# A change to a kernel

A Trainium2 kernel in raw Bass. Each change is traced through the code before it is run; then its result is given, and at the end why.

## The inputs

The reference program's inputs, by name, type and shape:

~~~text
x: float32 [2, 1024, 256]
ctx_1024: float32 [2, 77, 256]
mask_BxS2_bk0: bool [2, 77]
mask_Bx1xS2_if1: int32 [2, 1, 77]
L0_xattn_g1: float32 [256]
L0_xattn_b1: float32 [256]
L0_xattn_g2: float32 [256]
L0_xattn_b2: float32 [256]
L0_xattn_Wq: float32 [256, 1024]
L0_xattn_Wkv: float32 [256, 2048]
L0_xattn_Wout: float32 [1024, 256]
L0_ffn_gate_w: float32 [8, 256]
L0_ffn_expert_bias: float32 [8]
L0_ffn_w_up: float32 [8, 352, 256]
L0_ffn_w_down: float32 [8, 256, 352]
L0_ffn_shared_w_up: float32 [352, 256]
L0_ffn_shared_w_down: float32 [256, 352]
L1_xattn_Wq: float32 [256, 256]
L1_xattn_Wk: float32 [256, 256]
L1_xattn_Wv: float32 [256, 256]
L1_xattn_Wo: float32 [256, 256]
L1_ffn_w_gate: float32 [768, 256]
L1_ffn_w_up: float32 [768, 256]
L1_ffn_w_down: float32 [256, 768]
~~~

## The kernel

This version passes the check below. Parts that the changes do not touch are left out, as marked.

~~~python
from contextlib import ExitStack
import concourse.bass as bass
from concourse import mybir
ALU = mybir.AluOpType
ACT = mybir.ActivationFunctionType
AX = mybir.AxisListType
F32 = mybir.dt.float32
F32R = mybir.dt.float32r
BF16 = mybir.dt.bfloat16
I32 = mybir.dt.int32
U8 = mybir.dt.uint8
RMAX = bass.bass_isa.ReduceOp.max
ds = bass.ds
P = 128
B = 2
S = 1024
C = 77
CP = C + 1
D = 256
KT = D // P
NT = B * S // P
TB = 512
NTB = B * S // TB
EPS = 1e-5
MASKED = -1e30
# ... lines 26 to 37 stand in the diff
    with ExitStack() as stack:
        al = Alloc(nc, stack, "load")
        x_in = al.sem("x_in")
        ident_zero = al.sem("ident_zero")
        block = stack.enter_context(nc.Block())
        @block.sync
        def _(sp):
# ... lines 45 to 50 left out
        def _(pool):
# ... lines 52 to 55 left out
def norm_phase(nc, tag, x, ident, yt, yh, yl, twice=None):
    with ExitStack() as stack:
        al = Alloc(nc, stack, tag)
# ... lines 59 to 77 left out
        if twice:
# ... lines 79 to 82 left out
            ct = al.sb("ct", [P, KT, B, CP])
            pct = al.ps("pct", [P, KT, B, CP])
        block = stack.enter_context(nc.Block())
        rounds = 2 if twice else 1
        G = NT // 2
        if twice:
            @block.sync
            def _(sp):
# ... lines 91 to 94 left out
        def _(dve):
            nc.vector.memset(eps[:, :], EPS).then_inc(eps_set, 1)
            def moments(src, rows, n, first, count, done):
                with dve.Fori(0, count) as t:
                    nc.vector.bn_stats(stats[0:rows, ds(t + first, 1), :], src[0:rows, ds(t, 1), :]).then_inc(stats_done, 1)
# ... lines 100 to 104 left out
                nc.vector.reciprocal(r, r).then_inc(rstd_done, 1)
                dve.wait_ge(rstd_done, n)
            def normalise(dst, src, rows, first, count):
                with dve.Fori(0, count) as t:
                    nc.vector.tensor_scalar(dst[0:rows, ds(t, 1), :], src[0:rows, ds(t, 1), :],
                                            mv[0:rows, ds(t + first, 1), 0:1], rstd[0:rows, ds(t + first, 1)],
                                            ALU.subtract, ALU.mult).then_inc(y_done, 1)
            moments(x, P, 1, 0, NT, 0)
            normalise(y, x, P, 0, NT)
            if twice:
                dve.wait_ge(par_in, 32)
                moments(c_in, C, 2, NT, B, NT)
                normalise(cn, c_in, C, NT, B)
# ... lines 118 to 120 left out
                normalise(y, y, P, 0, NT)
            if yh is not None:
                with dve.Fori(0, G) as g:
# ... lines 124 to 127 left out
                    nc.vector.tensor_tensor(yl[:, :, ds(g * 2 * P, 2 * P)], part,
                                            f32(yh[:, :, :])[:, :, ds(g * 2 * P, 2 * P)], ALU.subtract)
# ... lines 130 to 135 left out
        def _(act):
# ... lines 137 to 151 left out
            with act.Fori(0, G // 4) as q:
                for i in range(4):
                    act.wait_ge(turned, q * 4 + i + 1)
                    for k in range(KT):
                        dst = yt[:, k:k + 1, ds((q * 4 + i) * 2 * P, 2 * P)]
# ... lines 157 to 159 left out
                        else:
                            nc.scalar.activation(dst, ptr[i][:, k:k + 1, :], ACT.Copy).then_inc(yt_done, 1)
        @block.tensor
        def _(pe):
# ... lines 164 to 180 left out
H0, DH = 16, 64
INNER = H0 * DH
NKT = S // P + 1
def value_phase(nc, wkv, yh, yl, ctx_h, ctx_l, v_dram):
    with ExitStack() as stack:
        al = Alloc(nc, stack, "val")
# ... lines 187 to 199 left out
        block = stack.enter_context(nc.Block())
        TILES = NT + B
        @block.sync
        def _(sp):
# ... lines 204 to 217 left out
        def _(dve):
# ... lines 219 to 221 left out
            nc.vector.tensor_tensor(wl[:, :, :], raw[:, :, :], f32(wh[:, :, :]), ALU.subtract).then_inc(w_split, 1)
# ... lines 223 to 232 left out
        def _(act):
            with act.Fori(0, NT // 2) as g:
                for i in range(2):
                    act.wait_ge(mm_done, g * 2)
                    col = (g * 2 + i) * P
                    nc.scalar.activation(zs[i][:, 0, :, :], f32(yh[:, :, :])[:, :, ds(col, P)], ACT.Copy)
                    nc.scalar.activation(zs[i][:, 1, :, :], f32(yl[:, :, :])[:, :, ds(col, P)], ACT.Copy).then_inc(z_ready, 1)
                for i in range(2):
                    act.wait_ge(mm_done, g * 2 + i + 1)
                    act.wait_ge(stored[i], g * 16)
                    nc.scalar.activation(vs[i][:, TB:2 * TB], pv[i][1][:, :], ACT.Copy).then_inc(v_act, 1)
            for b in range(B):
                act.wait_ge(mm_done, NT + b + 1)
                act.wait_ge(stored[b], NT // 2 * 16)
                nc.scalar.activation(vs[b][0:C, TB:2 * TB], pv[b][1][0:C, :], ACT.Copy).then_inc(v_act, 1)
        @block.tensor
        def _(pe):
            pe.wait_ge(w_split, 2)
            def tile(i, rows, high, low):
                for n in range(2):
                    cols = slice(n * TB, (n + 1) * TB)
                    parts = [(z, w, k) for k in range(KT) for z, w in ((high, wh), (high, wl), (low, wh))]
                    for m, (z, w, k) in enumerate(parts):
                        last = pe.matmul(pv[i][n][0:rows, :], z(k), w[:, k, cols],
# ... lines 257 to 263 left out
                    tile(i, P, lambda k: zs[i][:, 0, k, :], lambda k: zs[i][:, 1, k, :])
            pe.wait_ge(v_act, NT)
            pe.wait_ge(v_dve, NT)
            for b in range(B):
                tile(b, C, lambda k: ctx_h[:, k, b, 0:C], lambda k: ctx_l[:, k, b, 0:C])
# ... lines 269 to 291 stand in the diff
    JOBS = len(flat)
    first_job = [sum(len(s) for u in plan[:j] for s in u) for j in range(UNITS)]
# ... lines 294 to 302 stand in the diff
        wh = al.sb("wh", [P, KT, 2, P], F32R)
# ... lines 304 to 316 stand in the diff
        ones = al.sb("ones", [P, DH])
        onesr = al.sb("onesr", [P, P], F32R)
        mx = al.sb("mx", [P, 8, 3])
        negmax = al.sb("negmax", [P, 8])
        maxrow = al.sb("maxrow", [8, P], F32R)
        mrow_u = al.sb("mrow_u", [1, B, C], U8)
        mcol_u = al.sb("mcol_u", [P, B], U8)
        mrow = al.sb("mrow", [1, B, 4, CP], F32R)
# ... lines 325 to 327 left out
        side = [al.ps(f"side{i}", [P, TB]) for i in range(SIDE_BANKS)]
        par_in = al.sem("par_in")
        wo_in = al.sem("wo_in")
        mask_in = al.sem("mask_in")
        init_pool = al.sem("init_pool")
        init_dve = al.sem("init_dve")
        wh_done = al.sem("wh_done")
        wl_done = al.sem("wl_done")
# ... lines 336 to 341 stand in the diff
        exp_done = al.sem("exp_done")
# ... lines 343 to 348 stand in the diff
        HALF = slice(0, DH)
        LOWER = slice(DH, P)
        rows_of = (HALF, LOWER)
        @block.sync
        def _(sp):
            for s, w in ((0, wq), (1, wkv)):
                src = w[:, 0:INNER].rearrange("(k p) n -> p k n", p=P)
                sp.dma_start(wraw[:, :, s, 0:INNER], src).then_inc(par_in, 16)
                sp.dma_start(wraw[:, :, s, INNER:INNER + P], src[:, :, INNER - P:INNER]).then_inc(par_in, 16)
            sp.dma_start(mrow_u[:, :, :], mask.rearrange("(o b) s -> o b s", o=1)).then_inc(mask_in, 16)
            sp.dma_start(mcol_u[0:C, :], mask_cols).then_inc(mask_in, 16)
            def load_values(b, pair):
                rows = v_dram[b * (NKT - 1):(b + 1) * (NKT - 1), :, ds(pair * P, P)]
                sp.dma_start(v[b][:, 0:NKT - 1, :], rows.rearrange("t p n -> p t n")).then_inc(v_in[b], 16)
                sp.dma_start(v[b][0:C, NKT - 1, :], v_dram[NT + b, 0:C, ds(pair * P, P)]).then_inc(v_in[b], 16)
            def row_of_maxima(n, slot):
                sp.wait_ge(side_done, n + 1)
# ... lines 366 to 381 stand in the diff
            with sp.Fori(0, PAIRS - 1) as p:
# ... lines 383 to 388 stand in the diff
                for h in range(2):
                    nc.gpsimd.memset(f32(q2[s][h][:, :]), 0.0)
                    nc.gpsimd.memset(f32(k2[s][h][:, :]), 0.0)
            nc.gpsimd.memset(acc[1][:, :, :], 1.0)
            nc.gpsimd.memset(ones[:, :], 1.0)
            nc.gpsimd.memset(wo[:, 0, :], 0.0).then_inc(init_pool, 1)
            pool.sem_inc(acc_done, PSLOTS)
            with pool.Fori(0, PAIRS) as p:
# ... lines 397 to 403 stand in the diff
                        pool.wait_ge(exp_done, n + 1 + 2)
                        slot = probs[(j * NKT + t) % PSLOTS]
                        if t == 1:
                            nc.gpsimd.tensor_tensor(a[:, :, :], probs[(j * NKT) % PSLOTS][:, :, :], slot[:, :, :],
                                                    ALU.add).then_inc(acc_done, 2)
                        else:
                            pool.wait_ge(acc_done, n + PSLOTS)
                            nc.gpsimd.tensor_tensor(a[0:rows, :, :], a[0:rows, :, :], slot[0:rows, :, :],
                                                    ALU.add).then_inc(acc_done, 1)
# ... lines 413 to 452 stand in the diff
                        act.wait_ge(pv_done, g + 1)
                        act.wait_ge(acc_done, g + 1)
                        src = sc[(j * NKT + t) % 2][0:rows, :, :]
                        dst = probs[(j * NKT + t) % PSLOTS][0:rows, :, :]
                        if t < NKT - 1:
# ... lines 458 to 473 stand in the diff
            nc.vector.memset(f32(onesr[:, :]), 1.0)
            nc.vector.memset(f32(mrow[:, :, :, :]), MASKED)
            nc.vector.memset(o_raw[:, :], 0.0).then_inc(init_dve, 1)
            dve.wait_ge(mask_in, 32)
            dve.wait_ge(init_dve, 1)
            for i in range(4):
                nc.vector.tensor_scalar(mrow[:, :, i, 0:C], mrow_u[:, :, :], 1.0, -MASKED, ALU.subtract, ALU.mult)
            nc.vector.tensor_scalar(mcol[0:C, :], mcol_u[0:C, :], 1.0, -MASKED, ALU.subtract,
                                    ALU.mult).then_inc(init_dve, 1)
            dve.wait_ge(init_pool, 1)
            for s in range(2):
                for h in range(2):
                    last = nc.vector.memset(f32(k2[s][h][DH:DH + 1, :]), 1.0)
            last.then_inc(init_dve, 1)
            def weights(n, p):
                dve.wait_ge(wh_done, n)
                for s in range(2):
                    last = nc.vector.scalar_tensor_tensor(
# ... lines 492 to 498 stand in the diff
                    nc.vector.tensor_reduce(mx[:, i // 2, i % 2:i % 2 + 1], bank[:, :], AX.X,
                                            ALU.max).then_inc(side_done, 1)
                elif kind == "cmax":
                    nc.vector.tensor_reduce(mx[:, 4 * i:4 * i + 4, 2],
# ... lines 503 to 542 stand in the diff
                    u = p * UNITS + j
                    was = (j - 1) % UNITS
# ... lines 545 to 562 stand in the diff
            pe.wait_ge(init_pool, 1)
            pe.wait_ge(init_dve, 3)
            pe.wait_ge(wl_done, 1)
            PARTS = ((wh, yh, ctx_h), (wh, yl, ctx_l), (wl, yh, ctx_h))
            def job(kind, i, slot, unit, kslot, pslot, units):
                bank = side[slot]
                b = unit // 2
                if kind in "qk":
                    s = 0 if kind == "q" else 1
                    m = 0
                    w = CP if kind == "k" and i == 2 else TB
                    for k in range(KT):
                        for wt, lat, con in PARTS:
                            if w == CP:
                                rhs = con[:, k, b, :]
                            else:
                                at = b * S + (unit % 2 if kind == "q" else i) * TB
                                rhs = lat[:, k, at:at + TB]
                            last = pe.matmul(bank[:, 0:w], wt[:, k, s, :], rhs, start=(m == 0), stop=(m == 5))
                            m += 1
                elif kind == "max":
                    h, tile = i // 8, (i // 2) % 4
                    last = pe.matmul(bank[:, :], q1[unit % 2][h][:, tile * P:(tile + 1) * P],
                                     k1[kslot][h][:, (i % 2) * TB:(i % 2 + 1) * TB], start=True, stop=True)
                elif kind == "cmax":
                    pe.matmul(bank[:, 0:4 * CP], onesr[0:1, :], mrow[0:1, b, :, :].rearrange("o t c -> o (t c)"),
                              start=True, stop=True, skip_group_check=True)
                    for tile in range(4):
                        last = pe.matmul(bank[:, tile * CP:(tile + 1) * CP],
                                         q1[unit % 2][i][:, tile * P:(tile + 1) * P], k1[kslot][i][:, S:S + CP],
                                         start=False, stop=True, skip_group_check=True)
                elif kind == "turn":
                    pe.wait_ge(negmax_done, units)
                    last = pe.transpose(bank[0:8, 0:P], negmax[:, :], ident[:, :])
                elif kind == "sum":
                    pe.wait_ge(acc_done, units * NKT + PSLOTS)
# ... lines 599 to 605 stand in the diff
                                         wo[:, ds(pslot, 1), :], start=(tile == 0), stop=True, skip_group_check=True)
                return last
            def scores(j, t):
                rows = P if t < NKT - 1 else CP - 1
                dst = sc[(j * NKT + t) % 2]
                for h in range(2):
                    for m, (kk, qq) in enumerate(((k1, q1), (k2, q2))):
                        last = pe.matmul(dst[0:rows, h, :], kk[j // 2][h][:, t * P:t * P + rows], qq[j % 2][h][:, :],
                                         start=(m == 0), stop=(m == 1))
                last.then_inc(sc_ready, 1)
            def values(j, t):
                rows = P if t < NKT - 1 else C
                pr = probs[(j * NKT + t) % PSLOTS]
                for h in range(2):
                    last = pe.matmul(po[rows_of[h], :], v[j // 2][0:rows, t, rows_of[h]], pr[0:rows, h, :],
                                     start=(t == 0), stop=(t == NKT - 1), skip_group_check=True)
                last.then_inc(pv_done, 1)
            for n, (kind, i) in enumerate(prologue):
# ... lines 624 to 630 stand in the diff
            with pe.Fori(0, PAIRS) as p:
                n = 0
                for j in range(UNITS):
                    u = p * UNITS + j
                    def scores_of(t):
                        g = u * NKT + t
                        pe.wait_ge(exp_done, g + 1)
                        scores(j, t)
                    pe.wait_ge(row_in, u * 32 + 32)
                    scores_of(0)
                    for t in range(NKT):
# ... lines 642 to 648 stand in the diff
                                unit = i
                                if j == 2:
                                    pe.wait_ge(wl_done, p + 2)
                            elif kind == "k":
                                unit = 2 * ((j // 2 + 1) % 2)
# ... lines 654 to 660 stand in the diff
                                pslot, units = (j - 1) % 2, u
                            elif kind == "out":
                                pslot, units = (p if j == 0 else p + 1), u
                            job(kind, i, n % SIDE_BANKS, unit, kslot, pslot, units).then_inc(side_ready, 1)
# ... lines 665 to 676 stand in the diff
E = 8
HID = 352
HT = (HID + P - 1) // P
HR = [min(P, HID - i * P) for i in range(HT)]
LOW_ROW = 32
def experts_phase(nc, gate_w, bias, w_up, w_down, s_up, s_down, rank_c, pick_c, yt, yh, yl, x, ident):
    with ExitStack() as stack:
        al = Alloc(nc, stack, "moe")
# ... lines 685 to 738 left out
        block = stack.enter_context(nc.Block())
        @block.sync
        def _(sp):
            for dst, src in ((gate_raw[:, :, :], gate_w.rearrange("(k p) e -> p k e", p=P)),
                             (bias_row[:, :], bias.rearrange("(o e) -> o e", o=1)),
                             (rank[:, :], rank_c), (pick_raw[:, :, :], pick_c)):
                sp.dma_start(dst, src).then_inc(gate_in, 16)
# ... lines 746 to 754 left out
        def _(pool):
# ... lines 756 to 761 left out
        def _(act):
            for i in range(NTB):
                act.wait_ge(logit_ready, i + 1)
                nc.scalar.activation(logits[:, i * TB:(i + 1) * TB], pg[i][0:E, :], ACT.Copy).then_inc(logit_done, 1)
# ... lines 766 to 768 left out
            for k in range(KT):
                nc.scalar.activation(up[:, k, :, :], up_raw[:, k, :, :], ACT.Copy).then_inc(cast_up, 1)
            for i in range(NTB):
                act.wait_ge(wturned, i + 1)
                nc.scalar.activation(wrow[0:E, i * TB:(i + 1) * TB], pg[i][0:E, :], ACT.Copy).then_inc(w_high, 1)
            with act.Fori(0, NTB) as tb:
                for pos in range(E + 1):
                    e = pos - 1
                    for i in range(HT):
# ... lines 778 to 780 left out
                        dst = s_hidden if pos == 0 else hidden[e % 2]
                        nc.scalar.activation(dst[0:HR[i], i, :], pup[i][0:HR[i], :], ACT.Relu).then_inc(relu_done, 1)
        @block.vector
        def _(dve):
            steps = 0
            def link(instruction):
# ... lines 787 to 789 left out
                dve.wait_ge(chain, steps)
# ... lines 791 to 793 left out
            nc.vector.tensor_tensor(gate_l[:, :, :], gate_raw[:, :, :], f32(gate_h[:, :, :]),
                                    ALU.subtract).then_inc(gate_split, 1)
            dve.wait_ge(sh_in, 16 * (HT + 1))
            link(nc.vector.tensor_copy(sup_h[:, :, :], sup_raw[:, :, :]))
            nc.vector.tensor_tensor(sup_l[:, :, :], sup_raw[:, :, :], f32(sup_h[:, :, :]),
                                    ALU.subtract).then_inc(sh_split, 1)
# ... lines 800 to 819 left out
            nc.vector.tensor_tensor(weight[:, :, :], weight[:, :, :], score[:, :, :], ALU.mult).then_inc(chosen, 1)
            for i in range(NTB):
                dve.wait_ge(w_high, i + 1)
                cols = slice(i * TB, (i + 1) * TB)
                nc.vector.tensor_tensor(wrow[LOW_ROW:LOW_ROW + E, cols], pg[i][0:E, :], f32(wrow[0:E, cols]),
                                        ALU.subtract).then_inc(w_low, 1)
            def weigh(tb, e):
                dve.wait_ge(bc_ready, tb * E + (e + 1))
                dve.wait_ge(up_ready, tb * ((E + 1) * HT) + e * HT)
                nc.vector.tensor_tensor(routed[e % 2][:, :, :], yt[:, :, ds(tb * TB, TB)],
                                        pw[e % 2][:, :].unsqueeze(1).to_broadcast([P, KT, TB]),
                                        ALU.mult).then_inc(in_ready, 1)
            def square(tb, pos):
# ... lines 833 to 835 left out
                nc.vector.tensor_tensor(t[0:HR[2], 2, :], t[0:HR[2], 2, :], t[0:HR[2], 2, :],
                                        ALU.mult).then_inc(sq_done, 1)
            with dve.Fori(0, NTB) as tb:
# ... lines 839 to 844 left out
                for i in range(2):
                    dst = x[:, ds(tb * 4 + 2 * i, 2), :].rearrange("p t d -> p (t d)")
# ... lines 847 to 849 left out
        def _(pe):
# ... lines 851 to 875 left out
            def upward(tb, pos):
                if pos:
                    pe.wait_ge(in_ready, tb * E + pos)
                for i in range(HT):
                    cols = slice(i * P, i * P + HR[i])
# ... lines 881 to 918 left out
def narrow_attention_phase(nc, ctx_dram, mask, wq, wk, wv, wo, head_c, vw_dram, yh, yl, x, ident):
    with ExitStack() as stack:
        al = Alloc(nc, stack, "nar")
# ... lines 922 to 960 left out
        norm_done = al.sem("norm_done")
# ... lines 962 to 969 left out
        def _(sp):
# ... lines 971 to 984 left out
        def _(pool):
            with pool.Fori(0, B) as b:
                for i in range(TILES):
# ... lines 988 to 990 left out
                    nc.gpsimd.tensor_tensor(p[:, :, :], p[:, :, :],
                                            tot[i % 2][:, :].unsqueeze(2).to_broadcast([P, H1, C]),
                                            ALU.mult).then_inc(norm_done, 1)
        @block.scalar
        def _(act):
            act.wait_ge(ct_turned, 1)
            nc.scalar.activation(ct[:, :, :, :], ps[:, 0, 0:KT * B * C].rearrange("p (k b c) -> p k b c", k=KT, b=B),
                                 ACT.Copy).then_inc(ct_done, 1)
            for i in range(4):
                dst = (kt, vt)[i // 2]
                act.wait_ge(kv_ready, i + 1)
                nc.scalar.activation(dst[:, i % 2, :, :], ps[:, i, 0:B * C].rearrange("p (b c) -> p b c", b=B),
                                     ACT.Copy).then_inc(kv_done, 1)
            for n in range(B * H1):
                act.wait_ge(vw_ready, n + 1)
                nc.scalar.activation(vw[0:C, n // H1, n % H1, :], ptr[0:C, n % 3, 0:2, :].rearrange("p a b -> p (a b)"),
                                     ACT.Copy).then_inc(vw_done, 1)
            with act.Fori(0, B) as b:
# ... lines 1009 to 1012 left out
                def turn(i):
# ... lines 1014 to 1018 left out
                    nc.scalar.activation(prt[i % 2][0:LAST_C, NC - 1, :], ptr[0:LAST_C, 2, NC - 9, :],
                                         ACT.Copy).then_inc(prt_done, 1)
# ... lines 1021 to 1027 left out
        def _(dve):
            steps = 0
            def link(instruction):
# ... lines 1031 to 1033 left out
                dve.wait_ge(prep, steps)
# ... lines 1035 to 1050 left out
            with dve.Fori(0, B) as b:
                def finish(i):
                    n = b * TILES + i
                    dve.wait_ge(exp_done, n + 1)
                    dve.wait_ge(norm_done, b * TILES + max(i - 1, 0))
                    nc.vector.tensor_reduce(tot[i % 2][:, :], pr[i % 2][:, :, :], AX.X, ALU.add).then_inc(tot_done, 1)
                    dve.wait_ge(tot_done, n + 1)
                    nc.vector.reciprocal(tot[i % 2][:, :], tot[i % 2][:, :]).then_inc(inv_done, 1)
                def add(i):
                    n = b * TILES + i
                    dve.wait_ge(o_ready, n + 1)
                    dst = x[:, ds(n, 1), :].rearrange("p o d -> p (o d)")
                    nc.vector.tensor_tensor(dst, po[:, 0:D], dst, ALU.add).then_inc(x_done, 1)
                for i in range(TILES + LAG):
                    if i < TILES:
# ... lines 1066 to 1072 left out
                        nc.vector.tensor_tensor(
                            pr[i % 2][:, :, :].rearrange("p (g h) c -> p g h c", g=4), s,
                            top[i % 2][:, :].rearrange("p (g h) -> p g h", g=4).unsqueeze(3).to_broadcast([P, 4, HG, C]),
                            ALU.subtract).then_inc(sub_done, 1)
# ... lines 1077 to 1080 left out
        def _(pe):
# ... lines 1082 to 1106 left out
            with pe.Fori(0, B) as b:
# ... lines 1108 to 1124 left out
                def turn(i):
                    pe.wait_ge(norm_done, b * TILES + (i + 1))
                    pe.wait_ge(prt_done, b * TILES + i)
                    flat = pr[i % 2][:, :, :].rearrange("p h c -> p (h c)")
# ... lines 1129 to 1156 left out
def quantised_ffn_phase(nc, w_gate, w_up, w_down, yt, xh, xl, x, ident, out):
    with ExitStack() as stack:
        al = Alloc(nc, stack, "ffn")
# ... lines 1160 to 1204 left out
        def _(sp):
# ... lines 1206 to 1209 left out
            for b in range(B):
                dst = out[b].rearrange("(h t p) d -> h p t d", p=P, h=2)
                for h in range(2):
                    n = 2 * b + h
                    sp.wait_ge(y_done, 2 * (n + 1))
                    sp.dma_start(dst[h], x[:, 4 * n:4 * n + 4, :]).then_inc(stored, 16)
            sp.wait_ge(stored, 64)
        @block.gpsimd
        def _(pool):
# ... lines 1219 to 1222 left out
        def _(act):
            done = 0
            for n, (dst, count) in enumerate(((wt_h[0], 3), (wt_h[1], 3), (wd, 3))):
                for i in range(count):
                    done += 1
                    act.wait_ge(w_turned, done)
                    src = pm[(done - 1) % 8]
# ... lines 1230 to 1264 left out
            for n in range(NTB):
                cols = slice(n * TB, (n + 1) * TB)
# ... lines 1267 to 1269 left out
        def _(dve):
            steps = 0
            def link(instruction):
# ... lines 1273 to 1275 left out
                dve.wait_ge(chain, steps)
            def make_scale(n, times=None):
# ... lines 1278 to 1283 left out
                if times is None:
                    nc.vector.reciprocal(r, s).then_inc(scaled, 1)
                else:
                    link(nc.vector.reciprocal(r, s))
                    nc.vector.tensor_scalar(r, r, other, factor, ALU.mult, ALU.mult).then_inc(scaled, 1)
# ... lines 1289 to 1294 left out
            for n in range(3):
# ... lines 1296 to 1307 left out
                nc.vector.tensor_tensor(t, t, s.unsqueeze(2).to_broadcast([P, NB, BLOCK]), ALU.mult).then_inc(w_quant, 1)
# ... lines 1309 to 1313 left out
            nc.vector.tensor_tensor(xl[:, :, :], yt[:, :, :], f32(xh[:, :, :]), ALU.subtract).then_inc(x_quant, 1)
            for n in range(2):
                for i in range(3):
                    dve.wait_ge(w_high, 3 * n + i + 1)
                    src = pm[(3 * n + i) % 8]
                    for k in range(KT):
                        cols = slice(i * 2 * P, (i + 1) * 2 * P)
# ... lines 1321 to 1327 left out
            for t in range(FT):
                dve.wait_ge(g_round, t + 1)
                nc.vector.tensor_scalar(gate[:, t, :], gate[:, t, :], ROUND, None, ALU.subtract).then_inc(g_int, 1)
# ... lines 1331 to 1337 left out
            for t in range(FT):
# ... lines 1339 to 1342 left out
                nc.vector.tensor_tensor(gate[:, t, :], gate[:, t, :], sg, ALU.mult).then_inc(p_done, 1)
# ... lines 1344 to 1347 left out
            for t in range(FT):
                dve.wait_ge(p_round, t + 1)
                nc.vector.scalar_tensor_tensor(out=gate[:, t, :], in0=gate[:, t, :], scalar=ROUND, in1=upv[:, t, :],
                                               op0=ALU.subtract, op1=ALU.mult).then_inc(o_done, 1)
# ... lines 1352 to 1356 left out
            for n in range(NTB):
                cols = slice(n * TB, (n + 1) * TB)
                dve.wait_ge(o_round, n + 1)
                nc.vector.tensor_scalar(gate[:, :, cols], gate[:, :, cols], ROUND, None, ALU.subtract).then_inc(o_int, 1)
                for i in range(2):
                    dve.wait_ge(y_ready, 2 * n + i + 1)
                    dst = x[:, 4 * n + 2 * i:4 * n + 2 * i + 2, :].rearrange("p t d -> p (t d)")
                    nc.vector.scalar_tensor_tensor(out=dst, in0=pm[(2 * n + i) % 4][:, :], scalar=scale[:, O:O + 1],
                                                   in1=dst, op0=ALU.mult, op1=ALU.add).then_inc(y_done, 1)
        @block.tensor
        def _(pe):
            done = 0
            for n in range(3):
                pe.wait_ge(w_quant, n + 1)
                for i in range(3):
                    bank = pm[done % 8]
                    if done >= 8:
                        pe.wait_ge(w_low, 1)
                    for a in range(2):
                        for b in range(2):
                            if n < 2:
                                src, at = tmp[n][:, 2 * i + b, a * P:(a + 1) * P], (a * 2 + b) * P
                            else:
                                flat = tmp[2].rearrange("p t d -> p (t d)").rearrange("p (t f) -> p t f", t=KT)
                                f = 2 * i + a
                                src, at = flat[:, b, f * P:(f + 1) * P], (a * 2 + b) * P
# ... lines 1383 to 1402 left out
            for n in range(NTB):
                pe.wait_ge(o_int, n + 1)
                for i in range(2):
                    if 2 * n + i >= 4:
                        pe.wait_ge(y_done, 2 * n + i - 3)
                    bank = pm[(2 * n + i) % 4]
# ... lines 1409 to 1415 left out
def cross_attention_and_experts_twice(nc, a, out):
    v_dram = nc.dram_tensor("v_scratch", (NT + B, P, INNER), F32, kind="Internal").ap()
    vw_dram = nc.dram_tensor("vw_scratch", (B, HC, D), F32, kind="Internal").ap()
    with ExitStack() as stack:
        al = Alloc(nc, stack, "res")
# ... lines 1421 to 1425 left out
        with ExitStack() as first:
# ... lines 1427 to 1429 left out
            with nc.sbuf_tensor("yt0", [P, KT, B * S], F32) as yt:
# ... lines 1431 to 1434 left out
        yt = stack.enter_context(nc.sbuf_tensor("yt", [P, KT, B * S], F32))
# ... lines 1436 to 1481 left out
~~~

## The check

Each version is built for the chip and then run in the instruction-level simulator with its race detector on. The run must end, and the outputs must be finite and agree with the reference within bounds. A version can fail by a data race, a semaphore race, a deadlock, NaN or inf, wrong values, a read of memory that it has not written, or a refusal by the build. The simulator fills memory that was never written with NaN and refuses most reads of bytes that still belong to an earlier tile.

## Change 1, to the kernel above

~~~diff
--- before.py
+++ after.py
@@ -26,12 +26,15 @@
 class Alloc:
     def __init__(self, nc, stack, tag):
         self.nc, self.stack, self.tag = nc, stack, tag
+        self.sems = []
+        stack.callback(lambda: self.sems and nc.clear_and_free_semaphores(self.sems))
     def sb(self, name, shape, dt=F32):
         return self.stack.enter_context(self.nc.sbuf_tensor(f"{self.tag}_{name}", shape, dt))
     def ps(self, name, shape, dt=F32):
         return self.stack.enter_context(self.nc.psum_tensor(f"{self.tag}_{name}", shape, dt))
     def sem(self, name):
-        return self.stack.enter_context(self.nc.semaphore(f"{self.tag}_{name}"))
+        self.sems.append(self.nc.alloc_semaphore(f"{self.tag}_{name}"))
+        return self.sems[-1]
 def f32(ap):
     return ap.bitcast(F32)
 def load_phase(nc, x_dram, x, ident):
@@ -269,23 +272,17 @@
 UNITS = 4
 PAIRS = H0 // 2
 PSLOTS = 6
+NORM_STEP = 4
 SIDE_BANKS = 3
 def side_jobs(j):
-    steps = [[] for _ in range(NKT)]
     m = [("max", i) for i in range(16)]
-    steps[1] += m[0:3]
-    steps[2] += m[3:5] + [("sum", 0)]
-    steps[3] += m[5:9]
-    steps[4] += [("out", 0)] + m[9:12]
-    steps[5] += [("out", 1)] + m[12:16]
-    steps[6] += [("cmax", 0), ("cmax", 1)]
-    steps[7] += [("turn", 0)]
-    steps[8] += [("q", (j + 2) % UNITS)]
-    if j % 2 == 0:
-        steps[0] += [("k", 0)]
-        steps[2] += [("k", 1)]
-        steps[4] += [("k", 2)]
-    return steps
+    sum_, out, turn, q = [("sum", 0)], [("out", 0), ("out", 1)], [("turn", 0)], [("q", (j + 2) % UNITS)]
+    context = [("cmax", 0), ("cmax", 1)]
+    if j % 2:
+        return [m[0:2], m[2:5], m[5:6] + sum_, m[6:8], m[8:10], m[10:13], m[13:16] + context, turn + q, out]
+    k = [("k", i) for i in range(3)]
+    return [m[0:2], m[2:4] + k[0:1], m[4:6] + sum_, m[6:7] + k[1:2], m[7:10], m[10:13] + k[2:3],
+            m[13:16] + context, turn + q, out]
 def attention_phase(nc, wq, wkv, wout, mask, mask_cols, yh, yl, ctx_h, ctx_l, v_dram, x, ident):
     plan = [side_jobs(j) for j in range(UNITS)]
     flat = [job for unit in plan for step in unit for job in step]
@@ -294,9 +291,20 @@
     prologue = ([("k", 0), ("k", 1), ("k", 2), ("q", 0), ("q", 1)] + [("max", i) for i in range(16)]
                 + [("cmax", 0), ("cmax", 1), ("turn", 0)])
     PRO = len(prologue)
-    def before(n):
+    on_dve = [sum(kind != "sum" for kind, _ in flat[:n]) for n in range(JOBS + 1)]
+    DVE_JOBS = on_dve[JOBS]
+    sums = [n for n, (kind, _) in enumerate(flat) if kind == "sum"]
+    SPLITS = sum(kind in "qk" for kind, _ in flat)
+    PRO_SPLITS = sum(kind in "qk" for kind, _ in prologue)
+    splits = [("q" if kind == "q" else "k") for kind, _ in prologue + flat if kind in "qk"]
+    MOVES = {"q": 4, "k": 6}
+    def moved_before(p, h):
+        former = splits[(PRO_SPLITS + h) % 2:PRO_SPLITS + h:2]
+        of_a_pair = splits[PRO_SPLITS + h % 2::2]
+        return 16 * (p * sum(MOVES[kind] for kind in of_a_pair) + sum(MOVES[kind] for kind in former))
+    def user_before(n):
         back = next(m for m in range(1, JOBS) if ((n - m) % JOBS) % SIDE_BANKS == n % SIDE_BANKS)
-        return back
+        return (n - back) % JOBS, int(n - back < 0)
     with ExitStack() as stack:
         al = Alloc(nc, stack, "att")
         wraw = al.sb("wraw", [P, KT, 2, INNER + P])
@@ -304,13 +312,14 @@
         wl = al.sb("wl", [P, KT, 2, P], F32R)
         wo = al.sb("wo", [P, PAIRS + 1, D])
         KW = S + CP
-        q1 = [[al.sb(f"q1{s}{h}", [P, TB], F32R) for h in range(2)] for s in range(2)]
-        q2 = [[al.sb(f"q2{s}{h}", [P, TB], F32R) for h in range(2)] for s in range(2)]
+        q12 = [[al.sb(f"q{s}{h}", [P, 2, TB], F32R) for h in range(2)] for s in range(2)]
+        q1, q2 = ([[t[:, n, :] for t in slot] for slot in q12] for n in range(2))
         k1 = [[al.sb(f"k1{s}{h}", [P, KW], F32R) for h in range(2)] for s in range(2)]
         k2 = [[al.sb(f"k2{s}{h}", [P, KW], F32R) for h in range(2)] for s in range(2)]
         v = [al.sb(f"v{b}", [P, NKT, P]) for b in range(B)]
         probs = [al.sb(f"probs{i}", [P, 2, TB]) for i in range(PSLOTS)]
         acc = [al.sb(f"acc{i}", [P, 2, TB]) for i in range(2)]
+        stage = [al.sb(f"stage{i}", [P, 2, TB], F32R) for i in range(2)]
         o_raw = al.sb("o_raw", [P, TB])
         o_inv = al.sb("o_inv", [P, TB])
         o_norm = al.sb("o_norm", [P, TB])
@@ -336,6 +345,7 @@
         side_ready = al.sem("side_ready")
         side_done = al.sem("side_done")
         high_done = al.sem("high_done")
+        moved = [al.sem(f"moved{i}") for i in range(2)]
         negmax_done = al.sem("negmax_done")
         row_in = al.sem("row_in")
         sc_ready = al.sem("sc_ready")
@@ -343,6 +353,7 @@
         pv_done = al.sem("pv_done")
         acc_done = al.sem("acc_done")
         o_copied = al.sem("o_copied")
+        sum_done = al.sem("sum_done")
         norm_done = al.sem("norm_done")
         v_in = [al.sem(f"v_in{b}") for b in range(B)]
         block = stack.enter_context(nc.Block())
@@ -366,16 +377,42 @@
                 for h in range(2):
                     sp.dma_start(f32(q2[slot][h][DH:DH + 1, :]).rearrange("o (t p) -> o t p", p=P),
                                  f32(maxrow[4 * h:4 * h + 4, :])).then_inc(row_in, 16)
+            def move(kind, i, highs, n, slot, kslot):
+                w = CP if (kind, i) == ("k", 2) else TB
+                cols = slice(i * TB, i * TB + w)
+                sp.wait_ge(high_done, highs)
+                for h in range(2):
+                    src = f32(stage[slot][rows_of[h], 0, 0:w])
+                    if kind == "q":
+                        sp.dma_start(f32(q12[i % 2][h][HALF, :, :]),
+                                     src.unsqueeze(1).to_broadcast([DH, 2, TB])).then_inc(moved[slot], 16)
+                    else:
+                        for half in (HALF, LOWER):
+                            sp.dma_start(f32(k1[kslot][h][half, cols]), src).then_inc(moved[slot], 16)
+                sp.wait_ge(side_done, n)
+                for h in range(2):
+                    src = f32(stage[slot][rows_of[h], 1, 0:w])
+                    dst = q1[i % 2][h][LOWER, :] if kind == "q" else k2[kslot][h][HALF, cols]
+                    sp.dma_start(f32(dst), src).then_inc(moved[slot], 16)
             load_values(0, 0)
             load_values(1, 0)
             sp.dma_start(wo[:, 1:PAIRS + 1, :], wout.rearrange("(n p) d -> p n d", p=P)).then_inc(wo_in, 16)
             sp.wait_ge(init_pool, 1)
-            sp.wait_ge(init_dve, 1)
+            sp.wait_ge(init_dve, 3)
+            for n in range(PRO_SPLITS):
+                move(*prologue[n], n + 1, n + 1, n % 2, 0)
             row_of_maxima(PRO - 1, 0)
             def pair(p, last):
+                n = h = 0
                 for j in range(UNITS):
-                    turn = first_job[j] + sum(len(s) for s in plan[j][:7])
-                    row_of_maxima(p * JOBS + (PRO + turn), (j + 1) % 2)
+                    for kind, i in sum(plan[j], []):
+                        if kind in "qk":
+                            move(kind, i, p * SPLITS + (PRO_SPLITS + h + 1), p * DVE_JOBS + (PRO + on_dve[n + 1]),
+                                 (PRO_SPLITS + h) % 2, (j // 2 + 1) % 2)
+                            h += 1
+                        elif kind == "turn":
+                            row_of_maxima(p * DVE_JOBS + (PRO + on_dve[n]), (j + 1) % 2)
+                        n += 1
                     if j % 2 and not last:
                         sp.wait_ge(pv_done, (p * UNITS + j + 1) * NKT + PSLOTS)
                         load_values(j // 2, p + 1)
@@ -383,6 +420,8 @@
                 pair(p, False)
             pair(PAIRS - 1, True)
             sp.wait_ge(row_in, (PAIRS * UNITS + 1) * 32)
+            for i in range(2):
+                sp.wait_ge(moved[(PRO_SPLITS + i) % 2], moved_before(PAIRS, i))
         @block.gpsimd
         def _(pool):
             for s in range(2):
@@ -397,7 +436,7 @@
                 for j in range(UNITS):
                     u = p * UNITS + j
                     a = acc[j % 2]
-                    pool.wait_ge(norm_done, u)
+                    pool.wait_ge(norm_done, u + 1)
                     for t in range(1, NKT):
                         rows = P if t < NKT - 1 else C
                         n = u * NKT + t
@@ -413,40 +452,31 @@
         @block.scalar
         def _(act):
             act.sem_inc(exp_done, 2)
+            act.sem_inc(o_copied, 1)
             act.wait_ge(par_in, 16 * 4)
             def weights(p):
                 for s in range(2):
                     last = nc.scalar.activation(wh[:, :, s, :], wraw[:, :, s, ds(p * P, P)], ACT.Copy,
                                                 scale=0.125 if s == 0 else 1.0)
                 last.then_inc(wh_done, 1)
-            def high(job, n, highs, slot):
-                kind, i = job
+            def high(kind, i, n, bank, slot, moves):
                 act.wait_ge(side_ready, n + 1)
-                bank = side[slot]
-                for h in range(2):
-                    if kind == "q":
-                        nc.scalar.activation(q1[i % 2][h][HALF, :], bank[rows_of[h], :], ACT.Copy)
-                        last = nc.scalar.activation(q2[i % 2][h][HALF, :], bank[rows_of[h], :], ACT.Copy)
-                    else:
-                        i, kslot = i
-                        w = CP if i == 2 else TB
-                        for half in (HALF, LOWER):
-                            last = nc.scalar.activation(k1[kslot][h][half, i * TB:i * TB + w],
-                                                        bank[rows_of[h], 0:w], ACT.Copy)
-                        i = (i, kslot)
-                last.then_inc(high_done, 1)
+                if moves is not None:
+                    act.wait_ge(moved[slot], moves)
+                w = CP if (kind, i) == ("k", 2) else TB
+                nc.scalar.activation(stage[slot][:, 0, 0:w], side[bank][:, 0:w], ACT.Copy).then_inc(high_done, 1)
             weights(0)
-            highs = 0
             act.wait_ge(init_pool, 1)
             act.wait_ge(init_dve, 3)
             for n, job in enumerate(prologue):
                 if job[0] in "qk":
-                    high(("k", (job[1], 0)) if job[0] == "k" else job, n, highs, n % SIDE_BANKS)
+                    high(*job, n, n % SIDE_BANKS, n % 2, moved_before(0, n - PRO_SPLITS) if n >= 2 else None)
             with act.Fori(0, PAIRS) as p:
+                splits = 0
                 for j in range(UNITS):
                     u = p * UNITS + j
                     n = first_job[j]
-                    for t in range(NKT):
+                    def exponentials(t):
                         g = u * NKT + t
                         rows = P if t < NKT - 1 else C
                         act.wait_ge(sc_ready, g + 1)
@@ -458,16 +488,21 @@
                             nc.scalar.activation(dst, src, ACT.Exp).then_inc(exp_done, 1)
                         else:
                             nc.scalar.activation(dst, src, ACT.Exp, bias=mcol[0:C, j // 2:j // 2 + 1]).then_inc(exp_done, 1)
+                    exponentials(0)
+                    for t in range(NKT):
+                        if t + 1 < NKT:
+                            exponentials(t + 1)
                         if j == 2 and t == 0:
-                            act.wait_ge(side_done, p * JOBS + (PRO + first_job[2]))
+                            act.wait_ge(side_done, p * DVE_JOBS + (PRO + on_dve[first_job[2]]))
                             weights(p + 1)
                         for kind, i in plan[j][t]:
                             if kind in "qk":
-                                job = ("k", (i, (j // 2 + 1) % 2)) if kind == "k" else (kind, i)
-                                high(job, p * JOBS + (PRO + n), None, n % SIDE_BANKS)
+                                high(kind, i, p * JOBS + (PRO + n), n % SIDE_BANKS, (PRO_SPLITS + splits) % 2,
+                                     moved_before(p, splits))
+                                splits += 1
                             n += 1
-                    act.wait_ge(pv_done, (u + 1) * NKT + PSLOTS)
-                    act.wait_ge(norm_done, u + 1)
+                    act.wait_ge(pv_done, u * NKT + (NKT + PSLOTS))
+                    act.wait_ge(norm_done, u + (1 + 1))
                     nc.scalar.activation(o_raw[:, :], po[:, :], ACT.Copy).then_inc(o_copied, 1)
         @block.vector
         def _(dve):
@@ -492,7 +527,7 @@
                         out=wl[:, :, s, :], in0=wraw[:, :, s, ds(p * P, P)], scalar=0.125 if s == 0 else 1.0,
                         in1=f32(wh[:, :, s, :]), op0=ALU.mult, op1=ALU.subtract)
                 last.then_inc(wl_done, 1)
-            def job(kind, i, n, slot, highs, units, kslot):
+            def job(kind, i, n, d, slot, highs, highs_slot, units):
                 bank = side[slot]
                 dve.wait_ge(side_ready, n + 1)
                 if kind == "max":
@@ -503,40 +538,35 @@
                                             bank[:, 0:4 * CP].rearrange("p (t c) -> p t c", c=CP), AX.X,
                                             ALU.max).then_inc(side_done, 1)
                     if i == 1:
-                        dve.wait_ge(side_done, n + 1)
+                        dve.wait_ge(side_done, d + 1)
                         nc.vector.tensor_reduce(negmax[:, :], mx[:, :, :], AX.X, ALU.max,
                                                 negate=True).then_inc(negmax_done, 1)
                 elif kind == "turn":
                     dve.wait_ge(row_in, units * 32)
                     nc.vector.tensor_copy(maxrow[:, :], bank[0:8, 0:P]).then_inc(side_done, 1)
-                elif kind == "sum":
-                    nc.vector.reciprocal(o_inv[:, :], bank[:, :]).then_inc(side_done, 1)
-                    dve.wait_ge(side_done, n + 1)
-                    dve.wait_ge(o_copied, units)
-                    nc.vector.tensor_tensor(o_norm[:, :], o_raw[:, :], o_inv[:, :], ALU.mult).then_inc(norm_done, 1)
                 elif kind == "out":
                     tile = i
                     dst = x[:, tile:tile + 2, :].rearrange("p t d -> p (t d)")
                     nc.vector.tensor_tensor(dst, bank[:, :], dst, ALU.add).then_inc(side_done, 1)
                 else:
                     dve.wait_ge(high_done, highs + 1)
-                    for h in range(2):
-                        if kind == "q":
-                            hi = q1[i % 2][h][HALF, :]
-                            last = nc.vector.tensor_tensor(q1[i % 2][h][LOWER, :], bank[rows_of[h], :], f32(hi),
-                                                           ALU.subtract)
-                        else:
-                            w = CP if i == 2 else TB
-                            hi = k1[kslot][h][HALF, i * TB:i * TB + w]
-                            last = nc.vector.tensor_tensor(k2[kslot][h][HALF, i * TB:i * TB + w],
-                                                           bank[rows_of[h], 0:w], f32(hi), ALU.subtract)
+                    w = CP if (kind, i) == ("k", 2) else TB
+                    st = stage[highs_slot]
+                    last = nc.vector.tensor_tensor(st[:, 1, 0:w], bank[:, 0:w], f32(st[:, 0, 0:w]), ALU.subtract)
                     last.then_inc(side_done, 1)
+            def inverse(slot, quarter):
+                cols = slice(quarter * P, (quarter + 1) * P)
+                return nc.vector.reciprocal(o_inv[:, cols], side[slot][:, cols])
+            def normalise(units):
+                dve.wait_ge(sum_done, units + 1)
+                dve.wait_ge(o_copied, units + 1)
+                nc.vector.tensor_tensor(o_norm[:, :], o_raw[:, :], o_inv[:, :], ALU.mult).then_inc(norm_done, 1)
             weights(1, 0)
+            dve.sem_inc(norm_done, 1)
             highs = 0
             for n, (kind, i) in enumerate(prologue):
-                job(kind, i, n, n % SIDE_BANKS, highs, 0, 0)
+                job(kind, i, n, n, n % SIDE_BANKS, highs, highs % 2, 0)
                 highs += kind in "qk"
-            per_pair = sum(kind in "qk" for kind, _ in flat)
             with dve.Fori(0, PAIRS) as p:
                 n = h = 0
                 for j in range(UNITS):
@@ -545,18 +575,31 @@
                     for t in range(NKT):
                         if j == 2 and t == 0:
                             weights(p + 2, p + 1)
+                        if t == NORM_STEP:
+                            normalise(u)
                         for kind, i in plan[j][t]:
                             if kind == "out":
                                 i = was * (TB // P) + 2 * i
-                            units = u + 1 if kind == "turn" else u
-                            job(kind, i, p * JOBS + (PRO + n), n % SIDE_BANKS, p * per_pair + (highs + h), units,
-                                (j // 2 + 1) % 2)
+                            if kind == "sum":
+                                dve.wait_ge(side_ready, p * JOBS + (PRO + n + 1))
+                                inverse(n % SIDE_BANKS, 0)
+                                inverse(n % SIDE_BANKS, 1)
+                            else:
+                                job(kind, i, p * JOBS + (PRO + n), p * DVE_JOBS + (PRO + on_dve[n]), n % SIDE_BANKS,
+                                    p * SPLITS + (highs + h), (highs + h) % 2, u + 1)
+                            if n - 1 in sums:
+                                inverse((n - 1) % SIDE_BANKS, 2)
+                                inverse((n - 1) % SIDE_BANKS, 3).then_inc(sum_done, 1)
                             h += kind in "qk"
                             n += 1
             end = PAIRS * JOBS + PRO
-            job("sum", 0, end, 0, None, PAIRS * UNITS, None)
+            dve.wait_ge(side_ready, end + 1)
+            for quarter in range(4):
+                last = inverse(0, quarter)
+            last.then_inc(sum_done, 1)
+            normalise(PAIRS * UNITS)
             for i in range(2):
-                job("out", (UNITS - 1) * (TB // P) + 2 * i, end + 1 + i, 1 + i, None, None, None)
+                job("out", (UNITS - 1) * (TB // P) + 2 * i, end + 1 + i, None, 1 + i, None, None, None)
         @block.tensor
         def _(pe):
             pe.sem_inc(pv_done, PSLOTS)
@@ -599,7 +642,7 @@
                     for h in range(2):
                         last = pe.matmul(bank[rows_of[h], :], ones[:, :], acc[pslot][:, h, :], start=True, stop=True)
                 elif kind == "out":
-                    pe.wait_ge(norm_done, units + 1)
+                    pe.wait_ge(norm_done, units + (1 + 1))
                     for tile in range(2):
                         last = pe.matmul(bank[:, tile * D:(tile + 1) * D],
                                          o_norm[:, (2 * i + tile) * P:(2 * i + tile + 1) * P],
@@ -624,7 +667,8 @@
                 if n >= SIDE_BANKS:
                     pe.wait_ge(side_done, n - SIDE_BANKS + 1)
                 if kind == "max" and i == 0:
-                    pe.wait_ge(side_done, 5)
+                    for ahead in range(2):
+                        pe.wait_ge(moved[(PRO_SPLITS + ahead) % 2], moved_before(0, ahead))
                 job(kind, i, n % SIDE_BANKS, i if kind == "q" else 0, 0, None, 1).then_inc(side_ready, 1)
             pe.wait_ge(side_done, PRO)
             pe.wait_ge(wo_in, 16)
@@ -642,7 +686,11 @@
                         if t + 1 < NKT:
                             scores_of(t + 1)
                         for kind, i in plan[j][t]:
-                            pe.wait_ge(side_done, p * JOBS + (PRO + n - before(n) + 1))
+                            last, pairs_ago = user_before(n)
+                            if flat[last][0] == "sum":
+                                pe.wait_ge(sum_done, p * UNITS + (sum(f < last for f in sums) + 1 - UNITS * pairs_ago))
+                            else:
+                                pe.wait_ge(side_done, p * DVE_JOBS + (PRO + on_dve[last + 1] - DVE_JOBS * pairs_ago))
                             nxt = (j + 1) % UNITS
                             unit, kslot, pslot, units = nxt, nxt // 2, None, None
                             if kind == "q":
@@ -654,7 +702,9 @@
                                 if j == 2:
                                     pe.wait_ge(wl_done, p + 2)
                             elif kind == "max" and i == 0:
-                                pe.wait_ge(side_done, p * JOBS + (PRO + n))
+                                splits = sum(k in "qk" for k, _ in flat[:n])
+                                for ahead in range(2):
+                                    pe.wait_ge(moved[(PRO_SPLITS + splits + ahead) % 2], moved_before(p, splits + ahead))
                             elif kind == "turn":
                                 units = u + 2
                             elif kind == "sum":
@@ -665,12 +715,12 @@
                             n += 1
                         pe.wait_ge(exp_done, u * NKT + (t + 1 + 2))
                         if t == 0:
-                            pe.wait_ge(o_copied, u)
+                            pe.wait_ge(o_copied, u + 1)
                             if j % 2 == 0:
                                 pe.wait_ge(v_in[j // 2], p * 32 + 32)
                         values(j, t)
             end = PAIRS * JOBS + PRO
-            pe.wait_ge(side_done, end)
+            pe.wait_ge(side_done, PAIRS * DVE_JOBS + PRO)
             job("sum", 0, 0, 0, None, (UNITS - 1) % 2, PAIRS * UNITS).then_inc(side_ready, 1)
             for i in range(2):
                 job("out", i, 1 + i, 0, None, PAIRS, PAIRS * UNITS).then_inc(side_ready, 1)
~~~

### Trace

1. Hunks in order.
- `Alloc`: semaphores come from `alloc_semaphore`; one `clear_and_free_semaphores` callback per stack.
- `side_jobs`: new schedule; `NORM_STEP = 4`.
- Helpers: `on_dve`, `sums`, `splits`, `moved_before`, `user_before`.
- Buffers: `q12` holds `q1`/`q2`; `stage[2]` is new; semaphores `moved[2]` and `sum_done` are new.
- SP: `move` copies stage halves into q12, k1, k2; new counts and a final wait.
- Pool: `norm_done` threshold +1.
- ACT: exponentials run one step ahead; `high` writes `stage`; o_copied preset to 1.
- DVE: quartered reciprocal, separate `normalise`, splits into `stage`.
- PE: new bank waits, moved waits, thresholds +1.

2. Schedule size. Even j: 2+3+3+2+3+4+5+2+2 = 26. Odd j: 2+3+2+2+2+3+5+2+2 = 23. Both contain all 16 max jobs. JOBS = 98, DVE_JOBS = 94, PRO = 24, SPLITS = 10, PRO_SPLITS = 5. Slices 0:2, 2:4, 4:6, 6:7, 7:10, 10:13, 13:16 cover the even case.

3. Side banks. The bank is `n % 3` inside a pair, and 98 % 3 = 2. `user_before(0)`: m=1 gives 97 (bank 1), m=2 gives 96 (bank 0). n=1 gives 97; n=2 goes back 5 to 95. From n=3 it is three back. For n=0 the wait is p*94 + 24 + on_dve[97] - 94, the count after job 96 of the pair before. Jobs 95 to 97 are q, out, out, so no sum crosses a pair. For a job three after a sum, `sum_done` must reach p*4 + j + 1, which unit u=4p+j gives. DVE gives it after job s+1, which PE issues before s+3. No cycle; the two late quarters are read before the bank is rewritten.

4. side_done no longer counts sums. Every DVE job kind other than sum increments it once; `cmax` waits `d + 1`, with d = p*94 + 24 + on_dve[n]. SP's turn uses `row_of_maxima(p * DVE_JOBS + (PRO + on_dve[n]), ...)`, whose body waits n+1. Matching. side_ready still counts 98 a pair, and DVE waits it with JOBS. The final sum waits `end + 1`.

5. Normalise counts. `dve.sem_inc(norm_done, 1)` and `act.sem_inc(o_copied, 1)` preset both to 1. In unit u: sum_done becomes u+1 at step 3, after the job following the sum; `normalise(u)` at step 4 waits sum_done and o_copied at u+1, then norm_done = u+2. Unit 0: o_raw was memset, acc[1] is ones, wo slot 0 is zero, so the dummy output adds zero. Unit 17: o_copied = 18 after unit 16's copy. End: `normalise(32)` wants 33 and 33; sum_done is 32+1, o_copied 1+32; PE's out waits 34 = 1+32+1. All agree.

6. Can pool overwrite acc too early? Unit u writes acc[u%2]; its reader is the sum job of unit u-1. Pool waits norm_done u+1, meaning normalise(u-1), downstream of that matmul. Closed, and u=0 is met by the preset.

7. Are o_inv, o_norm and o_raw safe? `normalise` waits sum_done, attached to the last of four DVE reciprocals; the Trainium skill (VectorE page) warns that same-engine read-after-write needs a semaphore, and its PSUM page calls that queue strict FIFO, so the last one's completion stands for the earlier quarters. o_norm is rewritten at step 4 of the next unit, after DVE has awaited side_ready for both outs at step 8, so PE has finished reading. ACT overwrites o_raw only after norm_done u+2. Closed.

8. stage reuse. Slots alternate by split number; ten a pair keeps parity. Moves are 4 DMAs for q (two broadcast highs, two lows) and 6 for k (four highs, two lows), matching MOVES. Prologue n=2: `moved_before(0, -3)` takes splits[0:2:2] = one k, 96; ACT waits moved[0] >= 96 before rewriting slot 0. For p=8, i=1: prologue indices 0, 2, 4 plus 8 times indices 6, 8, 10, 12, 14. i=0 takes 1, 3 and 5, 7, 9, 11, 13. Complete. DVE writes plane 1 only after high_done, hence after ACT's moved wait.

9. Can moved be met by the wrong DMAs? The skill's DMA page warns about two in-flight DMAs sharing a semaphore with partial thresholds. Every threshold here is the total of all DMAs issued so far on that slot; the next split on the slot is issued only after high_done, itself after ACT's wait. PE's wait precedes the jobs that would create later splits. Closed.

10. Destination hazards. q for unit j+2 goes into q12[j%2], which unit j's scores read. The q job is at step 7; `scores_of(8)` precedes the step 7 jobs. The skill says matmuls complete in program order, so side_ready, high_done and the DMA follow all those reads. k at j=0 writes slot 1, last read by the former pair's unit 3; at j=2 it writes slot 0, last read by unit 1. Both come after in PE order.

11. Are the moved operands complete before use? PE waits at `max` i=0 for both parities with splits = 0, 4, 5, 9, covering every split of earlier units. q from unit j-1 is first used by unit j's max; k from unit 0 by unit 1's max. Scores come later still. In the prologue all five are awaited. q1 LOWER is never memset, yet the low move fills rows 64 to 127; k1 receives both halves; k2 and q2 upper rows come from the pool and DVE memsets, awaited by `init_pool` and init_dve 3. Row 64 of q2 is outside the moves.

12. Does ACT's reordering deadlock? ACT needs sc_ready for t+1 before high at step t; PE issues `scores_of(t + 1)` before step t's jobs. At t+1=6, acc_done must reach 9u+7; pool's first add gives 9u+8, needing only two exponentials and normalise(u-1). At j=2, ACT waits all DVE jobs before unit 2, then wh_done, wl_done; PE needs wl_done at step 1's k. Both lie behind already issued work. ACT's copy waits normalise(u), which depends on step 2's sum, not on the next unit.

13. SP blocking: after odd units it waits all values of the unit, with that unit's moves and turn already issued. PE's outs at step 8 need nothing more from SP; ACT's next high needs only earlier moves. DVE's turn waits row_in (u+1)*32, issued a unit before. No cycle.

14. Wh rewrite: q at j=1 is at step 7, before first_job[2]; its side_done is inside ACT's wait. DVE follows via wh_done. Safe.

15. Legality. SBUF to SBUF DMA from partitions 64 to 127 onto 0 to 63 keeps the partition in dim 0; the destination names each element once, and only the source repeats, which the DMA page allows. Both sides are F32, so no cast. DVE takes one PSUM input and one SBUF input. ACT writes stage from PSUM over 128 partitions, and DVE reads that bank after high_done, so the two never meet in it. `job` and `high` argument counts match (8 and 6).

16. Space. Attention buffers add to about 144 KB with stage's 8192 bytes; x, yh, yl, contexts and ident add about 52 KB: roughly 196 KB against 208 KiB. Whether yt0 is live then stands in left-out lines; attention does not take it.

17. Semaphore clearing. The callback is registered first, so it runs after the Block has exited. How the builder orders the clear against the next phase is not printed; the Trainium skill does not say. No printed line shows a fault.

18. Weighing: no fault was found in counts, banks or order. The riskiest new access is the broadcast DMA into q12 beside unit j's scores, closed by `sp.wait_ge(high_done, highs)` behind the step 7 job. The remaining risk is the semaphore clear. The forecast is a pass.

Verdict before the run: it passes the check (chance of passing: 83 in 100).

### Result

The version failed with a semaphore race.

~~~text
SemaphoreRace: Activation (I-309) waits for semaphore $100 n1_eps_set >= 1 but is not ordered after Pool (I-76) (cleared it to 0), which can make it false again: on hardware the wait may pass before that, after it, or never.
~~~

## Trying a fix

The message says that Activation (I-309) waits for $100, `n1_eps_set` >= 1, unordered after the clear to 0 by Pool (I-76). Change 1's `Alloc.sem` takes semaphores with `alloc_semaphore`, and the line `stack.callback(lambda: self.sems and nc.clear_and_free_semaphores(self.sems))` clears and frees them after the phase's Block. The load phase likely had $100 before, so `norm_phase` received it again. There the vector engine raises it once at `memset(eps[:, :], EPS).then_inc(eps_set, 1)`; a late clear on Pool can wipe that 1. Step 17 saw this gap but called nothing a fault. The repair has to order every engine after the clear. `Alloc` is the one place shared by all phases, and a barrier there keeps the batched clear. Callbacks run last registered first, so the barrier is registered before the clear.

~~~diff
--- before.py
+++ after.py
@@ -28,4 +28,5 @@
         self.nc, self.stack, self.tag = nc, stack, tag
         self.sems = []
+        stack.callback(lambda: self.sems and nc.all_engine_barrier())
         stack.callback(lambda: self.sems and nc.clear_and_free_semaphores(self.sems))
     def sb(self, name, shape, dt=F32):
~~~

Each phase's stack now clears its semaphores and then joins all engines, so no wait or increment of the next phase can precede the clear, `n1_eps_set` included. Counts, buffers and banks stay as they were. The risks are the builder's name for the barrier, which no printed kernel line uses, and a second fault in the attention phase that this early message hid. The trace found none there, so a pass is likelier. Chance of passing: 77 in 100.

The patched version passed the check.

The run bears out the cause: with a barrier run after the clear and nothing else changed, the race is gone and no second fault shows. The patched version was not run on a chip. The patch cures the fault and keeps the batched clear. It gives up any overlap between one phase's clear and the next phase's start. Because `Alloc` serves every printed phase, no other place needs mending.

## Why change 1 failed

The deciding rule is the message's: a wait on a reused semaphore must be ordered after the earlier clear, which can otherwise make it false again. The Trainium skill's architecture page adds that engines run in parallel and synchronize only through semaphores. A chip is exposed too and could hang, though this was not run.

Before the change these semaphores came from `nc.semaphore(...)` contexts. That version passed, but no printed line shows how their release is ordered.

The trace in hindsight. Step 17 reached the place and let it go. It noted that the order of the clear against the next phase is not printed, and counted that open question as no fault.

The printed code gave the case against that. The callback's one call is named for a clear and a free, no printed line puts a barrier after it, and a later `Alloc` can receive the freed numbers. Step 17 should have asked which instruction holds the first increment of a reused number, and the wait on it, behind the clear. A barrier when the Block closes would come before the clear and could not do so.

Step 18 named the clear only as "the remaining risk" and forecast a pass. The attention counts recheck: 98 jobs, 94 on DVE, 24 in the prologue, 10 splits. The failing run stopped on this race, so it confirmed none of those steps. The patched version keeps that code and passed.

To carry over. When a change clears and frees semaphores between phases, check that every engine that may increment or wait on a reused number is ordered after the clear itself; a barrier placed before the clear does not give that order.
